# Constants and per-chunk work buffers of the vector engine moved from SBUF into one shared PSUM bank

A Trainium2 kernel in raw Bass, reviewed for correctness before it was run.

## The reference

~~~python
import numpy as np
import jax
import jax.numpy as jnp
def _softmax(x, axis=-1):
    return jax.nn.softmax(x, axis=axis)
def _gelu(x):
    return jax.nn.gelu(x, approximate=True)
def _silu(x):
    return jax.nn.silu(x)
def _sigmoid(x):
    return jax.nn.sigmoid(x)
def _layernorm(x, axis=-1, eps=1e-05):
    m = jnp.mean(x, axis=axis, keepdims=True)
    v = jnp.var(x, axis=axis, keepdims=True)
    return (x - m) / jnp.sqrt(v + eps)
def _scatter_add(tgt, idx, src, axis=0):
    return tgt.at[idx].add(src)
def _segment_sum(src, seg, n):
    return jax.ops.segment_sum(src, seg, n)
kernel_name = 'mk_gnn_preln_d1_gnn_r8_c50dc4'
def setup_inputs(seed: int=0):
    np.random.seed(seed)
    _w = jnp.asarray
    def _rec_inputs():
        import jax
        import jax.numpy as jnp
        _gk = jax.random.key(seed)
        x = -0.0003713 + 1 * jax.random.normal(jax.random.fold_in(_gk, 1), (6250, 256), jnp.float32)
        _s = jax.random.randint(jax.random.fold_in(_gk, 2), (100000,), 0, 6250, jnp.int32)
        _d = jax.random.randint(jax.random.fold_in(_gk, 3), (100000,), 0, 6250, jnp.int32)
        _loop = jnp.arange(6250, dtype=jnp.int32)
        src = jnp.concatenate([_s, _d, _loop])
        dst = jnp.concatenate([_d, _s, _loop])
        _o = jnp.argsort(dst, stable=True)
        src = src[_o]
        dst = dst[_o]
        edge_attr_128 = -5.16925e-05 + 1.00005 * jax.random.normal(jax.random.fold_in(_gk, 11), (206250, 128), jnp.float32)
        return (x, src, dst, edge_attr_128)
    x, src, dst, edge_attr_128 = _rec_inputs()
    def _L0_gnn_setup():
        import jax, jax.numpy as jnp
        import numpy as np
        N_NODES = 6250
        N_EDGES = 100000
        IN_DIM = 256
        OUT_DIM = 256
        HEADS = 1
        EDGE_DIM = 128
        NEG_SLOPE = 0.01
        key = jax.random.key(seed)
        ks = jax.random.split(key, 8)
        x = jax.random.normal(ks[0], (N_NODES, IN_DIM), dtype=jnp.float32)
        edge_index = jax.random.randint(ks[1], (2, N_EDGES), 0, N_NODES, dtype=jnp.int64)
        edge_attr = jax.random.normal(ks[2], (N_EDGES, EDGE_DIM), dtype=jnp.float32)
        hc = HEADS * OUT_DIM
        Wn = jax.random.normal(ks[3], (hc, IN_DIM), dtype=jnp.float32) / np.sqrt(IN_DIM)
        bn = jnp.zeros((hc,), dtype=jnp.float32)
        We = jax.random.normal(ks[4], (hc, EDGE_DIM), dtype=jnp.float32) / np.sqrt(EDGE_DIM)
        be = jnp.zeros((hc,), dtype=jnp.float32)
        attn = jax.random.normal(ks[5], (1, HEADS, OUT_DIM), dtype=jnp.float32) * np.sqrt(2.0 / (HEADS * OUT_DIM + 1))
        return {'x': x, 'edge_index': edge_index, 'edge_attr': edge_attr, 'Wn': Wn, 'bn': bn, 'We': We, 'be': be, 'attn': attn}
    _L0_gnn_all = _L0_gnn_setup()
    _L0_gnn_in = {k: v for k, v in _L0_gnn_all.items() if k in ('Wn', 'bn', 'We', 'be', 'attn')}
    del _L0_gnn_all
    return {'x': x, 'src': src, 'dst': dst, 'edge_attr_128': edge_attr_128, 'L0_gnn_Wn': _L0_gnn_in['Wn'], 'L0_gnn_bn': _L0_gnn_in['bn'], 'L0_gnn_We': _L0_gnn_in['We'], 'L0_gnn_be': _L0_gnn_in['be'], 'L0_gnn_attn': _L0_gnn_in['attn']}
def reference(x, src, dst, edge_attr_128, L0_gnn_Wn, L0_gnn_bn, L0_gnn_We, L0_gnn_be, L0_gnn_attn):
    import jax
    import jax.numpy as jnp
    def _L0_gnn_ref(x, edge_index, edge_attr, Wn, bn, We, be, attn):
        import jax, jax.numpy as jnp
        import numpy as np
        N_NODES = 6250
        N_EDGES = 100000
        IN_DIM = 256
        OUT_DIM = 256
        HEADS = 1
        EDGE_DIM = 128
        NEG_SLOPE = 0.01
        N = x.shape[0]
        H, C = (attn.shape[1], attn.shape[2])
        src, dst = (edge_index[0], edge_index[1])
        h = x @ Wn.T + bn
        e = edge_attr @ We.T + be
        xj = h[src].reshape(-1, H, C)
        ee = e.reshape(-1, H, C)
        a = jax.nn.leaky_relu(jnp.sum((xj + ee) * attn, axis=-1), NEG_SLOPE)
        m = jax.ops.segment_max(a, dst, num_segments=N)
        a = jnp.exp(a - m[dst])
        denom = jax.ops.segment_sum(a, dst, num_segments=N)
        a = a / (denom[dst] + 1e-16)
        msg = (xj * a[..., None]).reshape(-1, H * C)
        out = jax.ops.segment_sum(msg, dst, num_segments=N)
        return jax.nn.relu(out)
    edge_index = jnp.stack([src, dst])
    h = jnp.maximum(_layernorm(x, axis=-1), 0.0)
    x = x + _L0_gnn_ref(h, edge_index, edge_attr_128, L0_gnn_Wn, L0_gnn_bn, L0_gnn_We, L0_gnn_be, L0_gnn_attn)
    return x
_drawn_inputs = setup_inputs
def setup_inputs(seed=0):
    import zlib
    import numpy as np
    out = dict(_drawn_inputs(seed))
    spreads = {'L0_gnn_bn': (0.0, 0.1), 'L0_gnn_be': (0.0, 2.0)}
    factors = {}
    for name, (base, spread) in spreads.items():
        noise = np.random.default_rng([zlib.crc32(name.encode()), seed]).standard_normal(out[name].shape)
        drawn = base * np.exp(spread * noise) if base else spread * noise
        out[name] = jnp.asarray(drawn.astype(out[name].dtype))
    for name, factor in factors.items():
        out[name] = (out[name] * factor).astype(out[name].dtype)
    return out
~~~

## The kernel before

This version passed the check below.

Parts that the change does not touch are left out, as marked.

~~~python
from contextlib import ExitStack
import concourse.bass as bass
from concourse import mybir
ALU = mybir.AluOpType
ACT = mybir.ActivationFunctionType
AX = mybir.AxisListType
F32 = mybir.dt.float32
I32 = mybir.dt.int32
P = 128
TILES = 12
SLOTS = 3
WINDOW = 64
CHUNK = TILES * P
GROUP_ROWS = 8
ROW_PAD = 8
NEG_SLOPE = 0.01
LN_EPS = 1e-5
DENOM_EPS = 1e-16
MASKED = -(2.0 ** 100)
NO_MAX = -(2.0 ** 90)
def chunks_of(n_edges):
    n = -(-n_edges // CHUNK)
    return -(-n // SLOTS) * SLOTS
def first_tile(c, n_edges):
    return TILES - min(TILES, max(1, -(-(n_edges - c * CHUNK) // P)))
def chunk_start(c, n_edges):
    return min(c * CHUNK, n_edges - (TILES - first_tile(c, n_edges)) * P)
def table_groups(rows_each):
    if rows_each <= GROUP_ROWS:
        return [(0, rows_each)]
    ends = (3, 4)
    middle = rows_each - sum(ends)
    n = -(-middle // GROUP_ROWS)
    counts = [ends[0]] + [middle // n + (i < middle % n) for i in range(n)] + [ends[1]]
    return [(sum(counts[:i]), count) for i, count in enumerate(counts)]
class FinishSemaphores:
    def __init__(self, sem, run):
# ... lines 38 to 45 left out
def gnn_layer(nc, x, src_slots, dst_slots, edge_attr, Wn, WnT, We, bn, vectors, out):
    N, D = x.shape
    E, DE = edge_attr.shape
    ROW = D + ROW_PAD
    ONE, SCORE = D, D + 1
    NCH = chunks_of(E)
    GROUPS = NCH // SLOTS
    H = D // P
    TP = max(p for p in range(1, P + 1) if N % p == 0)
    TABLE_GROUPS = table_groups(N // TP)
    BLOCKS = -(-N // P)
    WINDOWS = -(-N // WINDOW)
    NODE_COLS = BLOCKS * P + WINDOW
    SEL_EDGES = NCH * TILES
    assert D == 2 * P and DE == P and GROUPS >= 5 and NCH <= 512
    table = nc.dram_tensor("row_table", [N, ROW], F32, kind="Internal").ap()
    with ExitStack() as ctx:
        def sb(name, shape, dt=F32):
            return ctx.enter_context(nc.sbuf_tensor(name, shape, dt))
        def slots(stack, name, shape):
            return [stack.enter_context(nc.sbuf_tensor(f"{name}{s}", shape, F32)) for s in range(SLOTS)]
        def ps(name, shape):
            return ctx.enter_context(nc.psum_tensor(name, shape, F32))
        def sem(name):
            return ctx.enter_context(nc.semaphore(name))
        ident = sb("ident", [P, P])
        ones = sb("ones", [P, P])
        last_row = sb("last_row", [P, P])
        node_iota = sb("node_iota", [P, WINDOW])
        wn_sb = sb("wn_sb", [P, H, D])
        finish_w = sb("finish_w", [P, H + 1, D + 1])
        we_sb = sb("we_sb", [P, H, DE])
        cols = sb("cols", [P, 3, H])
        attn_wide = sb("attn_wide", [P, H, P])
        u_bc = sb("u_bc", [P, D])
        v_bc = sb("v_bc", [P, DE])
        score_const = sb("score_const", [P, 2])
        dst_loc = sb("dst_loc", [P, SEL_EDGES])
        base_bc = sb("base_bc", [P, NCH])
        base_i = sb("base_i", [P, NCH], I32)
        src_idx = sb("src_idx", [P, SLOTS, TILES], I32)
        node_max = sb("node_max", [P, NODE_COLS])
        sums = sb("sums", [P, H + 1, NODE_COLS])
        tile_max = sb("tile_max", [P, P])
        node_sums = sb("node_sums", [P, (H + 1) * P])
        finished_below = sb("finished_below", [P, NCH])
        outside_i = sb("outside_i", [P, 1], I32)
        sums_here = slots(ctx, "sums_here", [P, H + 1, P])
        x_here = slots(ctx, "x_here", [P, D])
        gained = slots(ctx, "gained", [P, D])
        total = slots(ctx, "total", [P, 1])
        inverse = slots(ctx, "inverse", [P, 1])
        dst_left = sb("dst_left", [P, TILES])
        below_end = sb("below_end", [P, TILES])
        in_window = sb("in_window", [P, TILES])
        t_maxT = ps("t_maxT", [P, P])
        t_maxB = ps("t_maxB", [P, WINDOW])
        t_node = ps("t_node", [P, D + 1])
        t_sums = ps("t_sums", [P, H + 1, P])
        t_out = [ps(f"t_out{s}", [P, 512]) for s in range(SLOTS)]
        t_setup = [t_out[0], t_out[1]]
        weights_in = sem("weights_in")
        dst_in = sem("dst_in")
        finish_w_in = sem("finish_w_in")
        consts_ready = sem("consts_ready")
        ident_ready = sem("ident_ready")
        state_ready = sem("state_ready")
        src_in = [sem(f"src_in{s}") for s in range(SLOTS)]
        attr_in = [sem(f"attr_in{s}") for s in range(SLOTS)]
        rows_in = [sem(f"rows_in{s}") for s in range(SLOTS)]
        once = FinishSemaphores(sem, "once")
        again = FinishSemaphores(sem, "again")
        setup_step = sem("setup_step")
        attn_ready = sem("attn_ready")
        spread_ready = sem("spread_ready")
        vectors_ready = sem("vectors_ready")
        dst_float = sem("dst_float")
        base_spread = sem("base_spread")
        x_in = [sem(f"x_in{q}") for q in range(len(TABLE_GROUPS))]
# ... lines 125 to 142 left out
        maxB_ready = sem("maxB_ready")
        new_max_ready = sem("new_max_ready")
        drop_ready = sem("drop_ready")
        max_stored = sem("max_stored")
        shifted = sem("shifted")
        decay_ready = sem("decay_ready")
        weights_ready = sem("weights_ready")
# ... lines 150 to 160 left out
        def stand(eng):
            eng.sem_inc(passed, 1)
        def per_tile(ap, t):
            return ap.unsqueeze(2).to_broadcast([P, TILES - t, WINDOW])
        def per_node(ap, t, end=TILES):
            return ap.unsqueeze(1).to_broadcast([P, end - t, WINDOW])
        def has(c, n):
            return not isinstance(c, int) or c >= n
        LAST = GROUPS - 1
        assert BLOCKS > LAST
        used = {0: (LAST - 3, LAST - 2)}
        def place(b, s):
            last_m, uses = used.get(s, (None, 0))
            used[s] = (b, uses + 1)
            return b, None if last_m is None else last_m + 1, s, uses, b, min(P, N - b * P)
        finish_in = {}
        first = LAST - 2
        for turn in (LAST - 1, LAST):
            even = turn * SLOTS * CHUNK * N // (E * P)
            count = max(1, min(SLOTS, even - first, BLOCKS - 1 - first))
            finish_in[turn] = [place(first + i, i) for i in range(count)]
            first += count
        behind_loop = [place(b, i % SLOTS) for i, b in enumerate(range(first, BLOCKS))]
        def in_turn(g):
            return g - 1, g - 1 if has(g, 2) else None, 0, g - 1, g - 1, P
        def each(step, eng, run, which):
            for block_of in which:
# ... lines 188 to 191 left out
        with ExitStack() as st:
            x_rows = st.enter_context(nc.sbuf_tensor("x_rows", [TP, N // TP, D], F32))
            t_rows = [st.enter_context(nc.sbuf_tensor(f"t_rows{s}", [TP, GROUP_ROWS, ROW], F32)) for s in range(SLOTS)]
# ... lines 195 to 200 left out
            def of_group(ap, q):
                first, count = TABLE_GROUPS[q]
                return ap.rearrange("(p r) c -> p r c", p=TP)[:, first:first + count, :]
            def group_rows(q):
                return range(TABLE_GROUPS[q][0], sum(TABLE_GROUPS[q])), range(TABLE_GROUPS[q][1])
            block = st.enter_context(nc.Block())
            @block.sync
            def _(sp):
# ... lines 209 to 215 left out
                    load_src(sp, s, s)
                sp.wait_ge(state_ready, 1)
                sp.dma_start(finish_w[:, 0:H, 0:D], WnT.rearrange("(h p) o -> p h o", p=P)).then_inc(finish_w_in, 16)
                sp.dma_start(finish_w[0:1, H, 0:D], bn.rearrange("(a d) -> a d", a=1)).then_inc(finish_w_in, 16)
            @block.gpsimd
            def _(pool):
                nc.gpsimd.memset(ones[:], 1.0)
                nc.gpsimd.memset(ident[:], 0.0)
                nc.gpsimd.memset(last_row[:], 0.0)
                nc.gpsimd.memset(node_sums[:], 0.0)
                nc.gpsimd.memset(tile_max[:], 0.0)
                for s in range(SLOTS):
                    nc.gpsimd.memset(t_rows[s][:, :, D:ROW], 0.0)
                plain = (LAST - 1) * SLOTS
                nc.gpsimd.iota(finished_below[:, 0:plain], pattern=[[P, LAST - 1], [0, SLOTS]], base=0,
                               channel_multiplier=0, allow_small_or_imprecise_dtypes=True)
                for turn, blocks in finish_in.items():
                    nc.gpsimd.memset(finished_below[:, turn * SLOTS:(turn + 1) * SLOTS], float((blocks[-1][0] + 1) * P))
                nc.gpsimd.iota(node_iota[:], pattern=[[1, WINDOW]], base=0, channel_multiplier=0,
                               allow_small_or_imprecise_dtypes=True)
                nc.gpsimd.memset(finish_w[:], 0.0).then_inc(state_ready, 1)
                pool.wait_ge(state_ready, 1)
                nc.gpsimd.affine_select(out=ident[:], in_=ident[:], compare_op=ALU.not_equal, fill=1.0,
                                        base=0, pattern=[[-1, P]], channel_multiplier=1)
                nc.gpsimd.affine_select(out=last_row[:], in_=last_row[:], compare_op=ALU.not_equal, fill=1.0,
                                        base=-(P - 1), pattern=[[0, P]], channel_multiplier=1)
                nc.gpsimd.affine_select(out=finish_w[:, H, D:D + 1], in_=finish_w[:, H, D:D + 1],
                                        compare_op=ALU.not_equal, fill=1.0,
                                        base=0, pattern=[[0, 1]], channel_multiplier=1)
                for s in range(SLOTS):
                    last = nc.gpsimd.memset(t_rows[s][:, :, ONE:ONE + 1], 1.0)
                last.then_inc(consts_ready, 1)
                nc.gpsimd.memset(node_max[:], NO_MAX)
                nc.gpsimd.memset(sums[:], 0.0).then_inc(state_ready, 1)
            @block.tensor
            def _(pe):
                pe.wait_ge(consts_ready, 1)
                pe.wait_ge(weights_in, 3 * 16)
                pe.wait_ge(attn_ready, 1)
                for h in range(H):
                    pe.matmul(t_setup[0][:, 0:D], attn_wide[:, h, :], wn_sb[:, h, :], start=(h == 0), stop=(h == H - 1))
                for h in range(H):
                    pe.matmul(t_setup[0][:, D:D + DE], attn_wide[:, h, :], we_sb[:, h, :], start=(h == 0), stop=(h == H - 1))
                for h in range(H):
                    mm = pe.matmul(t_setup[0][:, D + DE:D + DE + 2], attn_wide[:, h, :], cols[:, 1:3, h],
                                   start=(h == 0), stop=(h == H - 1))
                mm.then_inc(spread_ready, 1)
            def stats_of(dve, q):
                s = q % SLOTS
                dve.wait_ge(x_in[q], 16)
                for node, r in zip(*group_rows(q)):
                    last = nc.vector.bn_stats(stats[s][0:TP, r, :], x_rows[:, node, :])
                last.then_inc(stats_ready, 1)
                dve.wait_ge(stats_ready, q + 1)
                if q >= SLOTS:
                    dve.wait_ge(shift_ready, q - SLOTS + 1)
                    dve.wait_ge(dev_ready, q - SLOTS + 1)
                for r in range(TABLE_GROUPS[q][1]):
                    last = nc.vector.bn_aggr(mean_var[s][0:TP, r, :], stats[s][0:TP, r, :])
                last.then_inc(aggregated, 1)
                dve.wait_ge(aggregated, q + 1)
                here = slice(0, TABLE_GROUPS[q][1])
                nc.vector.tensor_scalar(var_eps[s][0:TP, here], mean_var[s][0:TP, here, 1], LN_EPS, None, ALU.add
                                        ).then_inc(var_ready, 1)
            def shift_of(dve, q):
                s = q % SLOTS
                here = slice(0, TABLE_GROUPS[q][1])
                dve.wait_ge(dev_ready, q + 1)
                if q >= SLOTS:
                    dve.wait_ge(normed, q - SLOTS + 1)
                nc.vector.reciprocal(rstd[s][0:TP, here], dev[s][0:TP, here]).then_inc(rstd_ready, 1)
                dve.wait_ge(rstd_ready, q + 1)
                nc.vector.scalar_tensor_tensor(shift[s][0:TP, here], mean_var[s][0:TP, here, 0], -1.0,
                                               rstd[s][0:TP, here], ALU.mult, ALU.mult).then_inc(shift_ready, 1)
            def node_scores(dve, q):
                s = q % SLOTS
                dve.wait_ge(normed, q + 1)
                for node, r in zip(*group_rows(q)):
                    last = nc.vector.tensor_tensor_reduce(x_rows[:, node, :], t_rows[s][:, r, 0:D], u_bc[0:TP, :], 1.0,
                                                          score_const[0:TP, 0:1], ALU.mult, ALU.add,
                                                          t_rows[s][:, r, SCORE:SCORE + 1])
                last.then_inc(row_ready, 1)
            @block.vector
            def _(dve):
                stats_of(dve, 0)
                dve.wait_ge(consts_ready, 1)
                dve.wait_ge(weights_in, 3 * 16)
                for h in range(H):
                    last = nc.vector.tensor_scalar(attn_wide[:, h, :], ones[:], cols[:, 0, h:h + 1], None, ALU.mult)
                last.then_inc(attn_ready, 1)
                shift_of(dve, 0)
                if len(TABLE_GROUPS) > 1:
                    stats_of(dve, 1)
                dve.wait_ge(spread_ready, 1)
                nc.vector.tensor_copy(u_bc[:], t_setup[0][:, 0:D])
                nc.vector.tensor_copy(v_bc[:], t_setup[0][:, D:D + DE])
                nc.vector.tensor_copy(score_const[:], t_setup[0][:, D + DE:D + DE + 2]).then_inc(setup_step, 1)
                dve.wait_ge(setup_step, 1)
                nc.vector.tensor_tensor(score_const[:, 0:1], score_const[:, 0:1], score_const[:, 1:2],
                                        ALU.add).then_inc(vectors_ready, 1)
                dve.wait_ge(vectors_ready, 1)
                for q in range(len(TABLE_GROUPS)):
                    if q + 1 < len(TABLE_GROUPS):
                        shift_of(dve, q + 1)
                    if q + 2 < len(TABLE_GROUPS):
                        stats_of(dve, q + 2)
                    node_scores(dve, q)
            @block.scalar
            def _(act):
                def deviation(q):
                    s = q % SLOTS
                    here = slice(0, TABLE_GROUPS[q][1])
                    act.wait_ge(var_ready, q + 1)
                    if q >= SLOTS:
                        act.wait_ge(rstd_ready, q - SLOTS + 1)
                    nc.scalar.activation(dev[s][0:TP, here], var_eps[s][0:TP, here], ACT.Sqrt).then_inc(dev_ready, 1)
                def store_rows(q):
                    act.wait_ge(row_ready, q + 1)
# ... lines 334 to 339 left out
                for q in range(len(TABLE_GROUPS)):
# ... lines 341 to 344 left out
                    for node, r in zip(*group_rows(q)):
                        last = nc.scalar.activation(t_rows[s][:, r, 0:D], x_rows[:, node, :], ACT.Relu,
                                                    bias=shift[s][0:TP, r:r + 1], scale=rstd[s][0:TP, r:r + 1])
                    last.then_inc(normed, 1)
                    if q + 2 < len(TABLE_GROUPS):
                        deviation(q + 2)
                    if q >= 1:
                        store_rows(q - 1)
                store_rows(len(TABLE_GROUPS) - 1)
                for s in range(SLOTS):
                    act.wait_ge(table_out[s], 16 * len(range(s, len(TABLE_GROUPS), SLOTS)))
        chunk_stack = ctx.enter_context(ExitStack())
        def chunk_sb(name, shape, dt=F32):
            return chunk_stack.enter_context(nc.sbuf_tensor(name, shape, dt))
        rows = chunk_sb("rows", [P, SLOTS, TILES, ROW])
        attr = chunk_sb("attr", [P, SLOTS, TILES, DE])
        attr_dot = chunk_sb("attr_dot", [P, TILES])
        score_sum = chunk_sb("score_sum", [P, TILES])
        score = chunk_sb("score", [P, TILES])
        masked = chunk_sb("masked", [P, TILES, WINDOW])
        weights = chunk_sb("weights", [P, SLOTS, TILES, WINDOW])
        chunk_max = chunk_sb("chunk_max", [WINDOW, 1])
        max_diag = chunk_sb("max_diag", [WINDOW, WINDOW])
        new_max = chunk_sb("new_max", [P, WINDOW])
        max_drop = chunk_sb("max_drop", [P, SLOTS, WINDOW])
        decay = chunk_sb("decay", [P, SLOTS, WINDOW])
        dst_i = chunk_sb("dst_i", [P, SEL_EDGES], I32)
        in_flag = dst_i[:].bitcast(F32)
        in_count = chunk_sb("in_count", [P, 1])
        def rows_at(ap, b, n):
            return ap[b * P:b * P + n, :] if isinstance(b, int) else ap[bass.ds(b * P, n), :]
        def load_x(eng, f, m, before, s, turn, b, n):
            if before is not None:
                eng.wait_ge(f.added, before)
                stand(eng)
            eng.dma_start(x_here[s][0:n, :], rows_at(x, b, n)).then_inc(f.x_in[s], 16)
        def take_sums(dve, f, m, before, s, turn, b, n):
            if before is not None:
                dve.wait_ge(f.projected, before)
                stand(dve)
            nc.vector.tensor_copy(sums_here[s][:], sums[:, :, bass.ds(b * P, P)]).then_inc(f.taken, 1)
        def project(pe, f, m, before, s, turn, b, n):
            pe.wait_ge(f.taken, m + 1)
            if before is not None:
# ... lines 389 to 397 left out
            nc.vector.tensor_scalar(total[s][:], t_out[s][:, D:D + 1], DENOM_EPS, None, ALU.add).then_inc(f.totalled, 1)
            dve.wait_ge(f.totalled, m + 1)
            nc.vector.reciprocal(inverse[s][:], total[s][:]).then_inc(f.inverted, 1)
        def average(act, f, m, before, s, turn, b, n):
            act.wait_ge(f.inverted, m + 1)
            if before is not None:
                act.wait_ge(f.stored[s], 16 * turn)
            nc.scalar.activation(gained[s][:], t_out[s][:, 0:D], ACT.Relu, scale=inverse[s][:, 0:1]).then_inc(f.averaged, 1)
        def add_x(eng, f, m, before, s, turn, b, n):
            eng.wait_ge(f.averaged, m + 1)
            eng.wait_ge(f.x_in[s], 16 * (turn + 1))
            eng.tensor_tensor(gained[s][0:n, :], gained[s][0:n, :], x_here[s][0:n, :], ALU.add).then_inc(f.added, 1)
        def store(eng, f, m, before, s, turn, b, n):
            eng.wait_ge(f.added, m + 1)
            eng.dma_start(rows_at(out, b, n), gained[s][0:n, :]).then_inc(f.stored[s], 16)
        def dot_attr(dve, s, landed, tiles):
            dve.wait_ge(attr_in[s], landed)
            for j in tiles:
                last = nc.vector.tensor_tensor_reduce(attr[:, s, j, :], attr[:, s, j, :], v_bc[:], 1.0, 0.0,
                                                      ALU.mult, ALU.add, attr_dot[:, j:j + 1])
            if tiles[-1] == TILES - 1:
                last.then_inc(attr_used, 1)
        def add_scores(dve, s, c, landed, t):
            dve.wait_ge(rows_in[s], landed)
            dve.wait_ge(attr_used, c + 1)
            nc.vector.tensor_tensor(score_sum[:, t:], attr_dot[:, t:], rows[:, s, t:, SCORE], ALU.add).then_inc(summed, 1)
            dve.wait_ge(summed, c + 1)
            nc.vector.scalar_tensor_tensor(score[:, t:], score_sum[:, t:], NEG_SLOPE, score_sum[:, t:],
                                           ALU.mult, ALU.max).then_inc(scored, 1)
        def compare(dve, dst_here, t):
            nc.vector.tensor_tensor(masked[:, t:, :], per_node(node_iota[:], t), per_tile(dst_here, t),
                                    ALU.not_equal).then_inc(differs, 1)
        def mask(dve, c, chunks, t):
            dve.wait_ge(differs, c + 1)
            dve.wait_ge(scored, chunks + 1)
            nc.vector.scalar_tensor_tensor(masked[:, t:, :], masked[:, t:, :], MASKED, per_tile(score[:, t:], t),
                                           ALU.mult, ALU.add).then_inc(masked_ready, 1)
            dve.wait_ge(masked_ready, c + 1)
            if has(c, 1):
                dve.wait_ge(maxT_ready, c)
            nc.vector.tensor_reduce(tile_max[:, 0:WINDOW], masked[:, t:, :].rearrange("p j n -> p n j"),
                                    AX.X, ALU.max).then_inc(tile_max_ready, 1)
        def chunk_maximum(dve, c):
            dve.wait_ge(maxT_ready, c + 1)
            nc.vector.tensor_reduce(chunk_max[:], t_maxT[0:WINDOW, :], AX.X, ALU.max).then_inc(chunk_max_ready, 1)
            dve.wait_ge(chunk_max_ready, c + 1)
            if has(c, 1):
                dve.wait_ge(maxB_ready, c)
            nc.vector.tensor_scalar(max_diag[:], ident[0:WINDOW, 0:WINDOW], chunk_max[:, 0:1], None,
                                    ALU.mult).then_inc(diag_ready, 1)
        def halves(t):
            mid = (t + TILES) // 2
            return slice(t, mid), slice(mid, TILES)
        def grow_maximum(dve, c, s, first_node, t):
            here = node_max[:, bass.ds(first_node, WINDOW)]
            dve.wait_ge(maxB_ready, c + 1)
            nc.vector.tensor_tensor(new_max[:], here, t_maxB[:], ALU.max).then_inc(new_max_ready, 1)
            dve.wait_ge(new_max_ready, c + 1)
            for part in halves(t):
                nc.vector.tensor_tensor(masked[:, part, :], masked[:, part, :],
                                        per_node(new_max[:], part.start, part.stop), ALU.subtract).then_inc(shifted, 1)
            if has(c, SLOTS):
                dve.wait_ge(decay_ready, c - SLOTS + 1)
            nc.vector.tensor_tensor(max_drop[:, s, :], here, new_max[:], ALU.subtract).then_inc(drop_ready, 1)
            dve.wait_ge(drop_ready, c + 1)
            nc.vector.tensor_tensor(here, new_max[:], new_max[:], ALU.max).then_inc(max_stored, 1)
        def add_sums(dve, c, s, first_node):
            here = sums[:, :, bass.ds(first_node, WINDOW)]
            dve.wait_ge(decay_ready, c + 1)
            if has(c, 1):
                dve.wait_ge(sums_added, c)
            nc.vector.tensor_tensor(here, here, decay[:, s, :].unsqueeze(1).to_broadcast([P, H + 1, WINDOW]),
                                    ALU.mult).then_inc(decayed, 1)
            dve.wait_ge(decayed, c + 1)
            dve.wait_ge(sums_ready, c + 1)
            nc.vector.tensor_tensor(here, here, t_sums[:, :, 0:WINDOW], ALU.add).then_inc(sums_added, 1)
        def turn_maxima(pe, c):
            pe.wait_ge(tile_max_ready, c + 1)
            if has(c, 1):
                pe.wait_ge(chunk_max_ready, c)
            pe.transpose(t_maxT[:], tile_max[:], ident[:]).then_inc(maxT_ready, 1)
        def spread_maxima(pe, c):
            pe.wait_ge(diag_ready, c + 1)
            if has(c, 1):
                pe.wait_ge(new_max_ready, c)
            pe.matmul(t_maxB[:], ones[0:WINDOW, :], max_diag[:], start=True, stop=True).then_inc(maxB_ready, 1)
        def multiply(pe, c, s, t):
            for half, part in enumerate(halves(t)):
                pe.wait_ge(weights_ready, 2 * c + half + 1)
                for j in range(part.start, part.stop):
                    mm = pe.matmul(t_node[0:WINDOW, :], weights[:, s, j, :], rows[:, s, j, 0:D + 1],
                                   start=(j == t), stop=(j == TILES - 1))
# ... lines 490 to 497 left out
        def exponentials(act, c, s, t):
            if has(c, SLOTS):
                act.wait_ge(multiplied, c - SLOTS + 1)
                stand(act)
            for half, part in enumerate(halves(t)):
                act.wait_ge(shifted, 2 * c + half + 1)
                nc.scalar.activation(weights[:, s, part, :], masked[:, part, :], ACT.Exp).then_inc(weights_ready, 1)
            act.wait_ge(drop_ready, c + 1)
            if has(c, SLOTS):
                act.wait_ge(decayed, c - SLOTS + 1)
            nc.scalar.activation(decay[:, s, :], max_drop[:, s, :], ACT.Exp).then_inc(decay_ready, 1)
        def copy_sums(act, c):
            act.wait_ge(multiplied, c + 1)
# ... lines 511 to 515 left out
        with ExitStack() as st:
            block = st.enter_context(nc.Block())
            last_turn = [(LAST * SLOTS + s, first_tile(LAST * SLOTS + s, E)) for s in range(SLOTS)]
            TURN_ROWS = 16 * TILES
            def rows_landed(c, g, s):
                if isinstance(c, int) and c >= LAST * SLOTS:
                    return TURN_ROWS * g + 16 * (TILES - first_tile(c, E))
                return TURN_ROWS * (g + 1)
            @block.sync
            def _(sp):
                def load(c, g, s, t=0, edges=None):
# ... lines 527 to 532 left out
                    if edges is None:
                        edges = edge_attr[bass.ds(c * CHUNK, CHUNK), :]
                    sp.dma_start(attr[:, s, t:, :], edges.rearrange("(p j) k -> p j k", p=P)).then_inc(attr_in[s], 16)
                sp.dma_start(dst_i[:], dst_slots).then_inc(dst_in, 16)
                for s in range(SLOTS):
# ... lines 538 to 545 left out
                each(store, sp, once, behind_loop)
            @block.gpsimd
            def _(pool):
                def gather(c, g, s, t=0):
# ... lines 550 to 565 left out
            def _(dve):
                def chunk(c, g, s, t=0, finishing=(), next_t=0):
                    def dot_part(i):
                        if next_t is None:
                            return
                        n = TILES - next_t
                        tiles = range(next_t + i * n // 3, next_t + (i + 1) * n // 3)
# ... lines 573 to 582 left out
                    dot_part(1)
                    here = dve.value_load(base_i[0:1, bass.ds(c, 1)], min_val=0, max_val=N - 1)
                    grow_maximum(dve, c, s, here, t)
                    if has(c, 1):
                        before = dve.value_load(base_i[0:1, bass.ds(c - 1, 1)], min_val=0, max_val=N - 1)
# ... lines 588 to 592 left out
                    if s == 2:
                        each(add_x, dve, once, finishing)
                    dve.wait_ge(max_stored, c + 1)
                    stand(dve)
                dve.wait_ge(dst_in, 16)
                nc.vector.tensor_copy(dst_loc[:], dst_i[:]).then_inc(dst_float, 1)
                dve.wait_ge(base_spread, 1)
                nc.vector.tensor_scalar(base_bc[:], t_setup[1][:, 0:NCH], float(WINDOW - 1), 0.0,
                                        ALU.subtract, ALU.max).then_inc(setup_step, 1)
                dve.wait_ge(setup_step, 2)
                nc.vector.tensor_copy(base_i[:], base_bc[:])
                dst_by_chunk = dst_loc[:].rearrange("p (c j) -> p c j", j=TILES)
                nc.vector.tensor_tensor(dst_by_chunk, dst_by_chunk,
                                        base_bc[:].unsqueeze(2).to_broadcast([P, NCH, TILES]),
                                        ALU.subtract).then_inc(setup_step, 1)
                dve.wait_ge(setup_step, 3)
                dot_attr(dve, 0, 16, range(TILES))
                for s in range(SLOTS):
                    chunk(s, 0, s)
                nc.vector.tensor_tensor(finished_below[:], finished_below[:], base_bc[:], ALU.subtract).then_inc(counted, 1)
                dve.wait_ge(counted, 1)
                nc.vector.tensor_scalar(finished_below[:], finished_below[:], 0.0, None, ALU.max).then_inc(counted, 1)
                dve.wait_ge(counted, 2)
                nc.vector.tensor_tensor(in_flag.rearrange("p (c j) -> p c j", j=TILES), dst_by_chunk,
# ... lines 617 to 625 left out
                dve.wait_ge(count_spread, 1)
                nc.vector.tensor_scalar(outside_i[:], t_setup[1][:, 0:1], -1.0, float(E), ALU.mult, ALU.add
                                        ).then_inc(outside_ready, 1)
                with dve.Fori(2, LAST - 1) as g:
# ... lines 630 to 640 left out
                for i in range(len(behind_loop) + 2):
                    each(take_sums, dve, once, behind_loop[i:i + 1])
                    each(invert, dve, once, behind_loop[max(0, i - 1):i])
                    each(add_x, dve, once, behind_loop[max(0, i - 2):max(0, i - 1)])
                dve.wait_ge(outside_ready, 1)
            @block.tensor
            def _(pe):
# ... lines 648 to 655 left out
                pe.wait_ge(dst_float, 1)
                pe.matmul(t_setup[1][:, 0:NCH], last_row[:],
                          dst_loc[:].rearrange("p (c j) -> p c j", j=TILES)[:, :, TILES - 1],
                          start=True, stop=True).then_inc(base_spread, 1)
                for s in range(SLOTS):
                    chunk(s, s)
                pe.wait_ge(counted, 5)
                pe.matmul(t_setup[1][:, 0:1], ones[:], in_count[:], start=True, stop=True).then_inc(count_spread, 1)
                pe.wait_ge(finish_w_in, 2 * 16)
                for s in range(SLOTS):
# ... lines 666 to 677 left out
            def _(act):
# ... lines 679 to 681 left out
                def finish_of(g):
                    if isinstance(g, int) and g in finish_in:
                        return finish_in[g]
                    return [in_turn(g)] if has(g, 1) else []
                def turn(g, chunks):
                    for s, (c, t) in enumerate(chunks):
# ... lines 688 to 695 left out
                def whole(g):
                    return [(g * SLOTS + s, 0) for s in range(SLOTS)]
                turn(0, whole(0))
                turn(1, whole(1))
# ... lines 700 to 703 left out
                for i in range(len(behind_loop) + 2):
                    each(load_x, act, once, behind_loop[i:i + 1])
                    each(average, act, once, behind_loop[max(0, i - 2):max(0, i - 1)])
        with ExitStack() as st:
            block = st.enter_context(nc.Block())
            def if_outside(eng):
                outside = eng.value_load(outside_i[0:1, 0:1], min_val=0, max_val=E)
                return eng.If(outside > 0)
            rows_before = rows_landed(LAST * SLOTS, LAST, 0)
            def again_blocks(*steps):
# ... lines 714 to 727 left out
            def _(sp):
# ... lines 729 to 731 left out
                with if_outside(sp):
                    def load(c, t, edges):
# ... lines 734 to 737 left out
                        load_src(sp, c, 0)
                        sp.dma_start(attr[:, 0, t:, :], edges.rearrange("(p j) k -> p j k", p=P)).then_inc(attr_in[0], 16)
                    with sp.Fori(0, LAST * SLOTS) as c:
                        load(c, 0, edge_attr[bass.ds(c * CHUNK, CHUNK), :])
# ... lines 742 to 747 left out
                    stand(sp)
            @block.gpsimd
            def _(pool):
                with if_outside(pool):
# ... lines 752 to 761 left out
            def _(dve):
                with if_outside(dve):
                    with dve.Fori(0, NCH) as c:
                        dot_attr(dve, 0, 16 * (GROUPS + c + 1), range(TILES))
                        add_scores(dve, 0, NCH + c, rows_before + TURN_ROWS * (c + 1), 0)
                        dst_here = dst_loc[:, bass.ds(c * TILES, TILES)]
                        nc.vector.tensor_scalar(below_end[:], dst_here, WINDOW - 0.5, None, ALU.is_lt).then_inc(left_step, 1)
                        nc.vector.tensor_tensor(dst_left[:], dst_here,
                                                base_bc[:, bass.ds(c, 1)].to_broadcast([P, TILES]), ALU.add)
                        dve.wait_ge(left_step, 3 * c + 1)
                        nc.vector.scalar_tensor_tensor(in_window[:], dst_here, -0.5, below_end[:], ALU.is_gt, ALU.mult
                                                       ).then_inc(left_step, 1)
                        dve.wait_ge(left_step, 3 * c + 2)
# ... lines 775 to 778 left out
                        with dve.Fori(0, WINDOWS) as w:
                            n = NCH + c * WINDOWS + w
                            compare(dve, dst_left[:], 0)
                            dve.wait_ge(differs, n + 1)
                            nc.vector.tensor_scalar(dst_left[:], dst_left[:], float(WINDOW), None, ALU.subtract
                                                    ).then_inc(left_moved, 1)
                            mask(dve, n, NCH + c, 0)
# ... lines 786 to 816 left out
def layout(src, dst):
    import numpy as np
    E = src.shape[0]
# ... lines 820 to 828 left out
def kernel(x, src, dst, edge_attr_128, L0_gnn_Wn, L0_gnn_bn, L0_gnn_We, L0_gnn_be, L0_gnn_attn):
# ... lines 830 to 841 left out
    aps = [nc.dram_tensor(f"in_{k}", a.shape, mybir.dt.from_np(a.dtype), kind="ExternalInput").ap()
           for k, a in arrays.items()]
    out = nc.dram_tensor("out", arrays["x"].shape, F32, kind="ExternalOutput").ap()
# ... lines 845 to 848 left out
~~~

## The change

The change gives most vector instructions of the chunk loop at most one SBUF tensor input, so that they compete less with GpSimd for the shared SBUF read port. One spare PSUM bank, `beside`, is cut into 64-column places that hold `v_bc`, `node_iota`, `new_max`, `decay` and `score`. The iota is still made in SBUF by GpSimd and is copied over once during setup. The maximum is stored as `max(here, new_max)`, so that this instruction also reads only one PSUM operand.

~~~diff
--- before.py
+++ after.py
@@ -70,16 +70,15 @@
             return ctx.enter_context(nc.semaphore(name))
         ident = sb("ident", [P, P])
         ones = sb("ones", [P, P])
         last_row = sb("last_row", [P, P])
-        node_iota = sb("node_iota", [P, WINDOW])
+        iota_sb = sb("iota_sb", [P, WINDOW])
         wn_sb = sb("wn_sb", [P, H, D])
         finish_w = sb("finish_w", [P, H + 1, D + 1])
         we_sb = sb("we_sb", [P, H, DE])
         cols = sb("cols", [P, 3, H])
         attn_wide = sb("attn_wide", [P, H, P])
         u_bc = sb("u_bc", [P, D])
-        v_bc = sb("v_bc", [P, DE])
         score_const = sb("score_const", [P, 2])
         dst_loc = sb("dst_loc", [P, SEL_EDGES])
         base_bc = sb("base_bc", [P, NCH])
         base_i = sb("base_i", [P, NCH], I32)
@@ -102,8 +101,20 @@
         t_maxB = ps("t_maxB", [P, WINDOW])
         t_node = ps("t_node", [P, D + 1])
         t_sums = ps("t_sums", [P, H + 1, P])
         t_out = [ps(f"t_out{s}", [P, 512]) for s in range(SLOTS)]
+        beside = ps("beside", [P, 512])
+        places = iter(range(0, 512, 64))
+        def beside_cols(n):
+            start = next(places)
+            for _ in range(-(-n // 64) - 1):
+                next(places)
+            return beside[:, start:start + n]
+        v_bc = beside_cols(DE)
+        node_iota = beside_cols(WINDOW)
+        new_max = beside_cols(WINDOW)
+        decay = beside_cols(SLOTS * WINDOW).rearrange("p (s n) -> p s n", s=SLOTS)
+        score = beside_cols(TILES)
         t_setup = [t_out[0], t_out[1]]
         weights_in = sem("weights_in")
         dst_in = sem("dst_in")
         finish_w_in = sem("finish_w_in")
@@ -230,9 +241,9 @@
                 nc.gpsimd.iota(finished_below[:, 0:plain], pattern=[[P, LAST - 1], [0, SLOTS]], base=0,
                                channel_multiplier=0, allow_small_or_imprecise_dtypes=True)
                 for turn, blocks in finish_in.items():
                     nc.gpsimd.memset(finished_below[:, turn * SLOTS:(turn + 1) * SLOTS], float((blocks[-1][0] + 1) * P))
-                nc.gpsimd.iota(node_iota[:], pattern=[[1, WINDOW]], base=0, channel_multiplier=0,
+                nc.gpsimd.iota(iota_sb[:], pattern=[[1, WINDOW]], base=0, channel_multiplier=0,
                                allow_small_or_imprecise_dtypes=True)
                 nc.gpsimd.memset(finish_w[:], 0.0).then_inc(state_ready, 1)
                 pool.wait_ge(state_ready, 1)
                 nc.gpsimd.affine_select(out=ident[:], in_=ident[:], compare_op=ALU.not_equal, fill=1.0,
@@ -307,9 +318,10 @@
                 if len(TABLE_GROUPS) > 1:
                     stats_of(dve, 1)
                 dve.wait_ge(spread_ready, 1)
                 nc.vector.tensor_copy(u_bc[:], t_setup[0][:, 0:D])
-                nc.vector.tensor_copy(v_bc[:], t_setup[0][:, D:D + DE])
+                nc.vector.tensor_copy(node_iota, iota_sb[:])
+                nc.vector.tensor_copy(v_bc, t_setup[0][:, D:D + DE])
                 nc.vector.tensor_copy(score_const[:], t_setup[0][:, D + DE:D + DE + 2]).then_inc(setup_step, 1)
                 dve.wait_ge(setup_step, 1)
                 nc.vector.tensor_tensor(score_const[:, 0:1], score_const[:, 0:1], score_const[:, 1:2],
                                         ALU.add).then_inc(vectors_ready, 1)
@@ -359,16 +371,13 @@
         rows = chunk_sb("rows", [P, SLOTS, TILES, ROW])
         attr = chunk_sb("attr", [P, SLOTS, TILES, DE])
         attr_dot = chunk_sb("attr_dot", [P, TILES])
         score_sum = chunk_sb("score_sum", [P, TILES])
-        score = chunk_sb("score", [P, TILES])
         masked = chunk_sb("masked", [P, TILES, WINDOW])
         weights = chunk_sb("weights", [P, SLOTS, TILES, WINDOW])
         chunk_max = chunk_sb("chunk_max", [WINDOW, 1])
         max_diag = chunk_sb("max_diag", [WINDOW, WINDOW])
-        new_max = chunk_sb("new_max", [P, WINDOW])
         max_drop = chunk_sb("max_drop", [P, SLOTS, WINDOW])
-        decay = chunk_sb("decay", [P, SLOTS, WINDOW])
         dst_i = chunk_sb("dst_i", [P, SEL_EDGES], I32)
         in_flag = dst_i[:].bitcast(F32)
         in_count = chunk_sb("in_count", [P, 1])
         def rows_at(ap, b, n):
@@ -412,9 +421,9 @@
             eng.dma_start(rows_at(out, b, n), gained[s][0:n, :]).then_inc(f.stored[s], 16)
         def dot_attr(dve, s, landed, tiles):
             dve.wait_ge(attr_in[s], landed)
             for j in tiles:
-                last = nc.vector.tensor_tensor_reduce(attr[:, s, j, :], attr[:, s, j, :], v_bc[:], 1.0, 0.0,
+                last = nc.vector.tensor_tensor_reduce(attr[:, s, j, :], attr[:, s, j, :], v_bc, 1.0, 0.0,
                                                       ALU.mult, ALU.add, attr_dot[:, j:j + 1])
             if tiles[-1] == TILES - 1:
                 last.then_inc(attr_used, 1)
         def add_scores(dve, s, c, landed, t):
@@ -424,9 +433,9 @@
             dve.wait_ge(summed, c + 1)
             nc.vector.scalar_tensor_tensor(score[:, t:], score_sum[:, t:], NEG_SLOPE, score_sum[:, t:],
                                            ALU.mult, ALU.max).then_inc(scored, 1)
         def compare(dve, dst_here, t):
-            nc.vector.tensor_tensor(masked[:, t:, :], per_node(node_iota[:], t), per_tile(dst_here, t),
+            nc.vector.tensor_tensor(masked[:, t:, :], per_node(node_iota, t), per_tile(dst_here, t),
                                     ALU.not_equal).then_inc(differs, 1)
         def mask(dve, c, chunks, t):
             dve.wait_ge(differs, c + 1)
             dve.wait_ge(scored, chunks + 1)
@@ -450,18 +459,18 @@
             return slice(t, mid), slice(mid, TILES)
         def grow_maximum(dve, c, s, first_node, t):
             here = node_max[:, bass.ds(first_node, WINDOW)]
             dve.wait_ge(maxB_ready, c + 1)
-            nc.vector.tensor_tensor(new_max[:], here, t_maxB[:], ALU.max).then_inc(new_max_ready, 1)
+            nc.vector.tensor_tensor(new_max, here, t_maxB[:], ALU.max).then_inc(new_max_ready, 1)
             dve.wait_ge(new_max_ready, c + 1)
             for part in halves(t):
                 nc.vector.tensor_tensor(masked[:, part, :], masked[:, part, :],
-                                        per_node(new_max[:], part.start, part.stop), ALU.subtract).then_inc(shifted, 1)
+                                        per_node(new_max, part.start, part.stop), ALU.subtract).then_inc(shifted, 1)
             if has(c, SLOTS):
                 dve.wait_ge(decay_ready, c - SLOTS + 1)
-            nc.vector.tensor_tensor(max_drop[:, s, :], here, new_max[:], ALU.subtract).then_inc(drop_ready, 1)
+            nc.vector.tensor_tensor(max_drop[:, s, :], here, new_max, ALU.subtract).then_inc(drop_ready, 1)
             dve.wait_ge(drop_ready, c + 1)
-            nc.vector.tensor_tensor(here, new_max[:], new_max[:], ALU.max).then_inc(max_stored, 1)
+            nc.vector.tensor_tensor(here, here, new_max, ALU.max).then_inc(max_stored, 1)
         def add_sums(dve, c, s, first_node):
             here = sums[:, :, bass.ds(first_node, WINDOW)]
             dve.wait_ge(decay_ready, c + 1)
             if has(c, 1):
~~~

## The check

The check is the build for the chip, then a run in the instruction-level simulator with its race detector on. The run must end, and the outputs must be finite and agree with the reference within bounds. The ways it can end:

A. it passes
B. a data race: two accesses to the same memory (SBUF, PSUM or DRAM) that nothing orders, a PSUM bank conflict among them
C. a semaphore race: a wait that different increments can meet, or an increment or clear that is not ordered with a wait and can change what the wait sees
D. deadlock or hang: instructions wait on each other for ever, whether the build finds the cycle, the simulator stops, or the run times out
E. NaN or inf turns up in an output or on the way
F. wrong values: finite, but they differ from the reference by more than the check allows
G. a read of memory that was never written or still holds another tile's data, or an access out of bounds
H. the build refuses the kernel: no space, an operand or instruction that the hardware rules do not allow, or a check of the builder such as low-precision accumulation
I. the chip stops the program with an error

## The review, before the run

**Space.** The PSUM tensors were `t_maxT`, `t_maxB`, `t_node`, `t_sums` and three `t_out`, which is seven banks at one bank each. `beside` is the eighth and last. Its eight places go to `v_bc` 0–127, `node_iota` 128–191, `new_max` 192–255, `decay` 256–447 and `score` 448–459. The iterator yields exactly 2+1+1+3+1 = 8 places, so nothing overlaps and `next` does not run out.

**Operand rules.** The Trainium skill's page "PSUM — Partial Sum Buffer" allows a VectorE instruction one PSUM tensor input.
- `new_max` is made from `here` (SBUF) and `t_maxB`.
- The shift uses `masked` and `new_max`; the drop uses `here` and `new_max`.
- The old store would have read `new_max` twice and is now `here, here, new_max`.
- `compare`, `mask`, `dot_attr` and `add_sums` each have one PSUM input.
- Every write to `beside` is fp32. In the code shown, GpSimd touches only `iota_sb`. Safe.

**Setup order.** `tensor_copy(node_iota, iota_sb[:])` follows `dve.wait_ge(consts_ready, 1)`. The iota precedes the `finish_w` memset that raises `state_ready`, on which Pool waits before it raises `consts_ready`. The existing read of `ones` relies on the same chain. `v_bc` and `node_iota` are first read in the next Block. Safe.

**Values and initialisation.** `new_max >= here`, so `max(here, new_max)` equals `new_max`. All 64 columns of `new_max` and of each `decay` slot are written on 128 partitions before use. `score[:, t:]` is read only from `t`. No matmul targets this bank, so written-bits play no part.

**Semaphores.** No increment or wait was added or removed. At byte level, `decay[:, s, :]` is still guarded by `decay_ready` towards DVE and by `decayed, c - SLOTS + 1` towards ACT. `score` and `new_max` are written and read by DVE alone, behind `scored` and `new_max_ready`.

**Bank ownership.** This is the doubtful place. In the code shown, every other bank is handed from engine to engine by a semaphore. `beside` is read and written by DVE throughout the loop, while ACT writes it with `nc.scalar.activation(decay[:, s, :], max_drop[:, s, :], ACT.Exp)`. The same PSUM page says that two engines in one bank and quadrant collide even at disjoint columns, ACT against DVE included, and that the hardware does not arbitrate.

Take chunk 0. ACT's write waits for `shifted` 1 and 2 and for `drop_ready` 1. DVE raises `drop_ready` and waits only for its own `drop_ready, c + 1`. It then reads `new_max` in `tensor_tensor(here, here, new_max, ALU.max)`. Both instructions become eligible at the same increment, and neither waits for the other.

DVE's own wait for this `decay` write is `decay_ready, c + 1` in `add_sums(c)`, which runs in the following chunk after `grow_maximum(c + 1)`. Before that wait DVE runs further `dot_attr` (`v_bc`), `compare` (`node_iota`), `add_scores` and `mask` (`score`). None of these is ordered against the `decay` write of chunk c.

Time does not separate them. The second Exp half covers 6×64 = 384 elements, about 0.5 µs. The `decay` write therefore starts roughly half a microsecond after the last subtract and lasts about 0.2 µs. DVE needs about 0.4 µs for the drop and the store, and then goes on to more work that touches `beside`. An overlap is likely in most of the 135 chunks.

When these buffers lay in SBUF the same schedule was legal, because these ACT and DVE accesses were to disjoint SBUF addresses and needed no order between them. A detector that compares byte ranges only would accept the new version; one that treats a PSUM bank as the unit would not.

**Least trust:** the ACT write of `decay` into the bank that DVE uses all the time.

A 0.27, B 0.60, C 0.01, D 0.02, E 0.01, F 0.03, G 0.01, H 0.04, I 0.01

Forecast: B

## The result

The version failed with a data race.

~~~text
PsumBankConflict: PSUM bank conflict (core 0): Activation WRITE(beside) and the earlier DVE READ(beside) both use PSUM bank 7, partitions 0-31, and nothing orders them: the earlier instruction is DVE instruction #294 and engine Activation is only synchronized with DVE instructions through #286. Two engines may not access one 2048-byte PSUM bank within the same 32-partition quadrant at the same time, reads included and whether or not their bytes overlap (here partitions 0-127 on DVE and 0-127 on Activation): the bank is one single-ported RAM per partition and the hardware does not arbitrate. On trn2 the NEFF runs to completion and NRT reports TRAINIUM_NC_ERROR_TYPE_PSUM_COLLISION (NRT_EXEC_COMPLETED_WITH_ERR, code 1004), a colliding read can return corrupted data and a colliding Activation or DVE write is mostly dropped; measured for every pairing of a PE write, an Activation read or write and a DVE read or write in one block, clean across quadrants and across banks. Order the two with a semaphore wait, or put them on different banks. (neuron-cc's scheduler fences such pairs, in a pass concourse does not run; Tile serializes the accesses to each PSUM bank.)
Prior Instruction I-993 : DVE TENSOR_TENSOR_REDUCE out=[dt.float32@attr_set+2944:[[4608, 128], [1, 128]], dt.float32@attr_dot_set+11:[[12, 128], [1, 1]]] in=[dt.float32@attr_set+2944:[[4608, 128], [1, 128]], dt.float32@beside_set:[[512, 128], [1, 128]], 0, 1] isa_opcode=174 verify=True op_name=TENSOR_TENSOR_REDUCE rd1_en=True subdim=0 shape=CustomDveShape.TTSS imm2=0.0 row=1 perf_max=0 stateful=False 
Current Instruction I-2697 : ACT Activation wait:S[drop_ready]>=1 out=[dt.float32@beside_set+256:[[512, 128], [1, 64]]] in=[dt.float32@max_drop_set:[[192, 128], [1, 64]], 0, 1, 0] func=ActivationFunctionType.Exp  update:S[decay_ready]++1
~~~

## The repair

A later version passed the same check. Against the failing version:

~~~diff
--- before.py
+++ after.py
@@ -97,29 +97,22 @@
         dst_left = sb("dst_left", [P, TILES])
         below_end = sb("below_end", [P, TILES])
         in_window = sb("in_window", [P, TILES])
         t_maxT = ps("t_maxT", [P, P])
         t_maxB = ps("t_maxB", [P, WINDOW])
         t_node = ps("t_node", [P, D + 1])
         t_sums = ps("t_sums", [P, H + 1, P])
         t_out = [ps(f"t_out{s}", [P, 512]) for s in range(SLOTS)]
         beside = ps("beside", [P, 512])
-        places = iter(range(0, 512, 64))
-        def beside_cols(n):
-            start = next(places)
-            for _ in range(-(-n // 64) - 1):
-                next(places)
-            return beside[:, start:start + n]
-        v_bc = beside_cols(DE)
-        node_iota = beside_cols(WINDOW)
-        new_max = beside_cols(WINDOW)
-        decay = beside_cols(SLOTS * WINDOW).rearrange("p (s n) -> p s n", s=SLOTS)
-        score = beside_cols(TILES)
+        v_bc = beside[:, 0:DE]
+        node_iota = beside[:, DE:DE + WINDOW]
+        new_max = beside[:, DE + WINDOW:DE + 2 * WINDOW]
+        score = beside[:, DE + 2 * WINDOW:DE + 2 * WINDOW + TILES]
         t_setup = [t_out[0], t_out[1]]
         weights_in = sem("weights_in")
         dst_in = sem("dst_in")
         finish_w_in = sem("finish_w_in")
         consts_ready = sem("consts_ready")
         ident_ready = sem("ident_ready")
         state_ready = sem("state_ready")
         src_in = [sem(f"src_in{s}") for s in range(SLOTS)]
         attr_in = [sem(f"attr_in{s}") for s in range(SLOTS)]
@@ -370,18 +363,19 @@
             return chunk_stack.enter_context(nc.sbuf_tensor(name, shape, dt))
         rows = chunk_sb("rows", [P, SLOTS, TILES, ROW])
         attr = chunk_sb("attr", [P, SLOTS, TILES, DE])
         attr_dot = chunk_sb("attr_dot", [P, TILES])
         score_sum = chunk_sb("score_sum", [P, TILES])
         masked = chunk_sb("masked", [P, TILES, WINDOW])
         weights = chunk_sb("weights", [P, SLOTS, TILES, WINDOW])
         chunk_max = chunk_sb("chunk_max", [WINDOW, 1])
         max_diag = chunk_sb("max_diag", [WINDOW, WINDOW])
+        decay = chunk_sb("decay", [P, SLOTS, WINDOW])
         max_drop = chunk_sb("max_drop", [P, SLOTS, WINDOW])
         dst_i = chunk_sb("dst_i", [P, SEL_EDGES], I32)
         in_flag = dst_i[:].bitcast(F32)
         in_count = chunk_sb("in_count", [P, 1])
         def rows_at(ap, b, n):
             return ap[b * P:b * P + n, :] if isinstance(b, int) else ap[bass.ds(b * P, n), :]
         def load_x(eng, f, m, before, s, turn, b, n):
             if before is not None:
                 eng.wait_ge(f.added, before)
~~~

## Which parts matter

Each of these was run through the same check:

- only the part of the repair at lines 379 to 379 (from `max_drop = chunk_sb("max_drop", [P, SLOTS, WINDOW])`) of the failing version: passed the check

## Why

**The fault.** The change puts `decay` in the same PSUM bank as the constants that DVE reads throughout the loop. The lines are `decay = beside_cols(SLOTS * WINDOW).rearrange("p (s n) -> p s n", s=SLOTS)` beside `v_bc = beside_cols(DE)`, both cut from `beside = ps("beside", [P, 512])`. ACT writes `decay`, and DVE reads or writes everything else in the bank. No semaphore was added, so the old schedule, legal while these were separate SBUF tensors, now has two engines in one bank.

**Reading the message.**
- The ACT instruction writes `beside` from column 256. `v_bc` takes columns 0–127, `node_iota` 128–191 and `new_max` 192–255, so column 256 is slot 0 of `decay`.
- It carries `wait:S[drop_ready]>=1`. From `act.wait_ge(drop_ready, c + 1)` this gives c = 0, so it is chunk 0's Exp into `decay`.
- The DVE instruction reads `beside` columns 0–127, which is `v_bc`. Its `attr` offset is 2944, and a slot of `attr` holds 12 × 128 = 1536 elements. Since 2944 = 1536 + 11 × 128, this is slot 1, tile 11.
- With `next_t` at 0, tile 11 lies in the last third of `dot_part`, `range(8, 12)`. It is the dot product prepared for chunk 1 while DVE is still on chunk 0. The call that issues this third is among the lines left out.

**Order of events.**
1. DVE, in `grow_maximum` for chunk 0, writes `max_drop` and raises `drop_ready` to 1.
2. ACT may then start its `decay` write once its earlier Exps are done.
3. DVE does not wait for ACT. It goes on to `tensor_tensor(here, here, new_max, ALU.max)` and to the dot products that read `v_bc`.
4. In the code shown, DVE first waits for that write at `dve.wait_ge(decay_ready, c + 1)` in `add_sums`, which comes later.

The message agrees: ACT is synchronized with DVE only through #286, and the `v_bc` read is #294. That #286 is the `max_drop` instruction fits the wait, but its number is not printed. The columns do not overlap; the conflict is over bank 7 as a whole.

**The repair.** The line that removes the fault is `decay = chunk_sb("decay", [P, SLOTS, WINDOW])`. The part of the repair at line 379, which is this line, passed the check alone. There the `decay` cut from `beside` is still defined, but the later assignment replaces the name before any instruction uses it. ACT then writes SBUF, and in the code shown every remaining access to `beside` is by DVE. This is a cure: the second engine has left the bank.

The removal of `beside_cols` and the fixed slices for `v_bc`, `node_iota`, `new_max` and `score` are tidying. They move `score` from column 448 to column 256 and were not needed for the pass.

**What is not settled.** The tool stops at one pair. The read of `new_max` in the store and the later accesses to `node_iota` and `score` look equally unordered against the `decay` write, but no message names them. Making DVE wait on `decay_ready` before its next use of `beside` should also order the pair, at the price of a stall (not run). With `decay` back in SBUF, the multiply in `add_sums` has two SBUF inputs again; no timing is shown.

## On a chip

Yes, whenever the two accesses overlap in time: the Trainium skill's page "PSUM — Partial Sum Buffer" reports that VectorE and ScalarE in one bank and quadrant raise `PSUM_COLLISION` even at disjoint columns, that colliding reads mostly return wrong data, and that colliding writes are mostly dropped, though a write that collided only with a read landed intact. For the pair named here, that would spoil the dot product taken with `v_bc`; a stale `decay` would need a collision with a DVE write to the bank, such as that of `score`. The run would as a rule end with status 1004, though the page also saw wrong reads without the error near the edge of the overlap. No chip run is shown, so how often the overlap would occur is open.

## The review in hindsight

The review named the cause and the letter. The deciding step was to treat the bank, not the bytes, as the thing to be ordered, and then to look for a wait between the two engines: "Both instructions become eligible at the same increment, and neither waits for the other."

Its worked example was the store that reads `new_max`. The tool named a later read, the dot product over `v_bc`, which the review lists among the accesses that precede the wait on `decay_ready`.

The chance of 0.27 for a pass appears to rest on "A detector that compares byte ranges only would accept the new version". The message settles that: it objects "whether or not their bytes overlap".

## What to carry to other kernels

When SBUF buffers are moved into a shared PSUM bank, list every engine that reads or writes any column of that bank. Semaphores that were enough for disjoint SBUF tensors may no longer suffice, because the unit of conflict is the bank and the 32-partition quadrant. For each access by a second engine, find the wait before it and the wait after it, and check what the first engine does in the same bank between them. Keeping such a bank to one engine removes the collision between engines, as moving `decay` back to SBUF did here; that engine's own dependent accesses still have to be checked for their waits.
